# A change to a kernel

A Trainium2 kernel in raw Bass. Each change is traced through the code before it is run; then its result is given, and at the end why.

## The inputs

From the reference program:

~~~python
kernel_name = 'mk_gnn_ffn_d1_gnn_r8_753b46'
~~~

The reference program's inputs, by name, type and shape:

~~~text
x: float32 [6250, 256]
src: int32 [200000]
dst: int32 [200000]
L0_gnn_W_l: float32 [256, 256]
L0_gnn_b_l: float32 [256]
L0_gnn_W_r: float32 [256, 256]
L0_gnn_ln_gamma: float32 [256]
L0_gnn_ln_beta: float32 [256]
L0_ffn_gate_w: float32 [256, 8]
L0_ffn_gate_b: float32 [8]
L0_ffn_w1: float32 [8, 256, 1024]
L0_ffn_b1: float32 [8, 1024]
L0_ffn_w2: float32 [8, 1024, 256]
L0_ffn_b2: float32 [8, 256]
~~~

## The kernel

This version passes the check below. Parts that the changes do not touch are left out, as marked.

~~~python
from contextlib import ExitStack
import concourse.bass as bass
from concourse import mybir
F32 = mybir.dt.float32
I32 = mybir.dt.int32
F16 = mybir.dt.float16
ALU = mybir.AluOpType
ACT = mybir.ActivationFunctionType
AX = mybir.AxisListType
P = 128
N, D = 6250, 256
E = 200000
X, F = 8, 1024
CAP = -(-5 * N // (4 * X))
EPS = 1e-5
NT = -(-N // P)
# ... lines 17 to 19 left out
ROW = D + 4
PROB, TOKEN, RSTD, NMR = D, D + 1, D + 2, D + 3
NOBODY = 1 << 20
G = 8
PAIRS = (NT - 1) // (2 * G)
assert NT == PAIRS * 2 * G + 1
T = 14
assert T % 2 == 0
COLS = 6
BLOCK = P * COLS
SLOTS = 4
RUNS = -(-E // (BLOCK * SLOTS))
HALVES_T = 2 * T
PAD_RUNS = RUNS + HALVES_T
PADDED = PAD_RUNS * SLOTS * BLOCK
# ... lines 35 to 38 left out
CT = -(-E // (P * P))
NC = CT * P
GD = 8
NG = T * P // GD
TG = P // GD
# ... lines 44 to 49 stand in the diff
SCALE = 4096.0
GROW = 2 * D + 2
TOK_TILES = -(-CAP // P)
TOK_LAST = CAP - (TOK_TILES - 1) * P
# ... lines 54 to 58 left out
class Own:
    def __init__(self, eng, sem):
        self.eng, self.sem, self.n, self.off, self.per = eng, sem, 0, None, None
    def __call__(self, ins):
        ins.then_inc(self.sem, 1)
        self.n += 1
        return ins
    def wait(self):
        self.eng.wait_ge(self.sem, self.n if self.off is None else self.off + self.n)
    def wait_apart(self, passed):
        self.wait()
        self.eng.sem_inc(passed, 1)
# ... lines 71 to 75 left out
def groups(eng, body, own=None, per=0):
# ... lines 77 to 84 left out
class Ranges:
    def __init__(self, eng, name, count, highest):
        self.eng, self.highest = eng, highest
        self.regs = [eng.alloc_register(f"{name}{k}") for k in range(2 * count)]
    def load(self, row, first):
        self.eng.load(self.regs, row[0:1, bass.ds(first * 2, len(self.regs))])
    def __getitem__(self, k):
# ... lines 92 to 97 stand in the diff
def gnn_moe(nc, x, src, dst, w_l, b_l, w_r, gamma, beta, gate_w, gate_b, w1, b1, w2, b2, out):
    ctx = ExitStack()
    with ctx:
        def sb(name, shape, dt=F32):
            return ctx.enter_context(nc.sbuf_tensor(name, shape, dt))
        def ps(name, shape):
            return ctx.enter_context(nc.psum_tensor(name, shape, F32))
        def sem(name):
            return ctx.enter_context(nc.semaphore(name))
        xn_table = nc.dram_tensor("xn_table", (N, 2 * D), F16).ap()
        slot_table = nc.dram_tensor("slot_table", (X * CAP, ROW), F32).ap()
        src_table = nc.dram_tensor("src_table", (PADDED,), I32).ap()
# ... lines 110 to 120 stand in the diff
        sums_flat = sb("sums", [P, (NT + 1) * CNT])
        sums_from_one = sums_flat[:, :].rearrange("p (t d) -> p t d", t=NT + 1)
        sums = sums_from_one[:, 1:NT + 1, :]
        gath_flat = sb("gath", [P, SLOTS * COLS * GROW // 2])
        gath = gath_flat[:, :].bitcast(F16).rearrange("p (s k d) -> p s k d", s=SLOTS, k=COLS)
        chunk_ranges = gath_flat[:, 0:2 * NC].rearrange("p (q w t) -> p w t q", w=2, q=P)
        reached = gath_flat[:, 2 * NC:3 * NC]
        res_stage = gath_flat[:, 0:2 * G * D].rearrange("p (b g d) -> p b g d", b=2, g=G)
        stage_flat = sb("stage", [P, 2 * G * ROW])
# ... lines 130 to 138 stand in the diff
        ones16 = sb("ones16", [P, 2], F16)
        zeros16 = sb("zeros16", [P, P], F16)
        group_base = sb("group_base", [P, NG])
        group_edges = sb("group_edges", [P, 2, ROUNDS])
        group_span = sb("group_span", [P, 2, ROUNDS])
# ... lines 144 to 149 stand in the diff
        lane = sb("lane", [P, P])
        tile_base = sb("tile_base", [P, NT])
        w_l_gamma = sb("w_l_gamma", [P, DK * D + D])
        w_l_sb = w_l_gamma[:, 0:DK * D].rearrange("p (k d) -> p k d", k=DK)
# ... lines 154 to 161 left out
        src_ix = sb("src_ix", [P, SLOTS, COLS], I32)
        dst_ix = sb("dst_ix", [P, SLOTS, COLS], I32)
# ... lines 164 to 188 left out
        picked, score, descend, before, place = (route(k) for k in range(5))
# ... lines 190 to 213 left out
        pG = ps("pG", [P, 512])
        pD = pR[0]
        pH = [ps(f"pH{b}", [P, 512]) for b in range(2)]
        x_in, consts_in, b1_in, table_filled = (sem(s) for s in (
            "x_in", "consts_in", "b1_in", "table_filled"))
        pe_passed, dve_passed = sem("pe_passed"), sem("dve_passed")
        pool_consts = sem("pool_consts")
        pool_step = sem("pool_step")
        dve_step = sem("dve_step")
        high_ready, pieces_ready = sem("high_ready"), sem("pieces_ready")
        xn_ready, xn_stored, stage_free, xs_ready, transposed0, xT_sb0, r_ps0, r_sb0, r_biased, b1T_ps, b1T_sb = (
            sem(s) for s in ("xn_ready", "xn_stored", "stage_free", "xs_ready", "transposed0", "xT_sb0", "r_ps0",
                             "r_sb0", "r_biased", "b1T_ps", "b1T_sb"))
        pads_set, padded, chunks_in, spans_found, spans_stored, spans_in, pairs_found, pairs_stored, pairs_in = (
            sem(s) for s in ("pads_set", "padded", "chunks_in", "spans_found", "spans_stored", "spans_in", "pairs_found",
# ... lines 229 to 238 stand in the diff
        gathered = [sem(f"gathered{s}") for s in range(SLOTS)]
        slot_claimed, block_done, onehot_ready, rel_ready, sum_ps, sum_added = (sem(s) for s in (
            "slot_claimed", "block_done", "onehot_ready", "rel_ready", "sum_ps", "sum_added"))
        sums_ready, mean_ready, xT_ps2, xT_sb2, f_ps, f_sb, g_sb, x1_ready, x1_stored, x2_ready, gT_ps, gT_sb, gate_ps, gate_sb = (
            sem(s) for s in ("sums_ready", "mean_ready", "xT_ps2", "xT_sb2", "f_ps", "f_sb", "g_sb", "x1_ready", "x1_stored",
                             "x2_ready", "gT_ps", "gT_sb", "gate_ps", "gate_sb"))
        shifted, exped, picked_ready, counts_ps, slots_ready, dispatched = (sem(s) for s in (
            "shifted", "exped", "picked_ready", "counts_ps", "slots_ready", "dispatched"))
        weights_in = [sem(f"weights_in{b}") for b in range(2)]
        rows_in = [sem(f"rows_in{b}") for b in range(2)]
        in_normed, inT_ps, inT_sb, hid_ps, hid_sb, y_ps, y_taken, y_ready = (sem(s) for s in (
            "in_normed", "inT_ps", "inT_sb", "hid_ps", "hid_sb", "y_ps", "y_taken", "y_ready"))
        b1_set = sem("b1_set")
        scattered = [sem(f"scattered{b}") for b in range(2)]
        scatter_claimed, final_free, tail_cleared = (sem(s) for s in ("scatter_claimed", "final_free", "tail_cleared"))
# ... lines 254 to 256 left out
        def _(sp):
# ... lines 258 to 262 left out
            for w, at in enumerate((src_table, dst_table)):
                sp.dma_start(at[E:PADDED].rearrange("(p n) -> p n", p=PAD_P), pad_ix[:, w, :]).then_inc(padded, 16)
            sp.wait_ge(padded, 64)
            for at, of in ((dst_chunks, dst_table), (src_chunks, src_table)):
                sp.dma_start(at.bitcast(I32).rearrange("p (t e) -> p t e", t=CT),
                             of[0:NC * P].rearrange("(t p e) -> p t e", t=CT, p=P)).then_inc(chunks_in, 16)
# ... lines 269 to 277 left out
            sp.dma_start(gath_flat[:, 0:2 * NC], chunk_table.rearrange("(a c) -> a c", a=1).to_broadcast([P, 2 * NC])
                         ).then_inc(spans_in, 16)
            sp.wait_ge(pairs_found, 1)
            sp.dma_start(pair_table.rearrange("(r p c) -> p r c", r=ROUNDS, p=GP), pair_span[0:GP, :, :]
# ... lines 282 to 287 stand in the diff
                    sp.dma_start(xn_table[bass.ds(t0 * P, G * P), :].rearrange("(t p) d -> p t d", p=P),
                                 pieces[:, bass.ds(t0, G), :]).then_inc(xn_stored, 16)
                else:
                    sp.dma_start(xn_table[t0 * P:N, :], pieces[0:LAST, t0, :]).then_inc(xn_stored, 16)
                sp.wait_ge(transposed0, t0 + nt)
                sp.sem_inc(stage_free, 1)
                sp.wait_ge(r_biased, t0 + nt)
                sp.dma_start(rows_table[:, bass.ds(t0, nt), :], rows[:, bass.ds(t0, nt), 0:D]).then_inc(rows_spilled, 16)
                sp.wait_ge(res_biased, t0 + nt)
                sp.dma_start(res_table[:, bass.ds(t0, nt), :], res_stage[:, b, 0:nt, :]).then_inc(res_spilled, 16)
# ... lines 298 to 303 stand in the diff
            with sp.Fori(0, all_runs) as k:
                for s in range(SLOTS):
                    sp.wait_ge(block_done, k * SLOTS + s + 1)
                    for at, of in ((src_ix, src_table), (dst_ix, dst_table)):
# ... lines 308 to 313 stand in the diff
                    sp.dma_start(out[bass.ds(t0 * P, G * P), :].rearrange("(t p) d -> p t d", p=P),
                                 rows[:, bass.ds(t0, G), 0:D]).then_inc(x1_stored, 16)
                else:
                    sp.dma_start(out[t0 * P:N, :], rows[0:LAST, t0, 0:D]).then_inc(x1_stored, 16)
# ... lines 318 to 323 left out
            def load_rows(e, b):
                first = e * CAP
# ... lines 326 to 329 left out
                sp.dma_start(slot_rows[b][0:TOK_LAST, TOK_TILES - 1, :],
                             slot_table[bass.ds(first + full, TOK_LAST), :]).then_inc(rows_in[b], 16)
# ... lines 332 to 346 left out
        def _(pool):
# ... lines 348 to 374 left out
            nc.gpsimd.memset(fill[:, TOKEN:TOKEN + 1].bitcast(I32), NOBODY).then_inc(fill_ready, 1)
            def biases(t0, nt, b, g):
                pool.wait_ge(xs_ready, g + 1)
                v = rows[:, bass.ds(t0, nt), 0:D]
                nc.gpsimd.tensor_tensor(v, v, beta_sb[:, :].unsqueeze(1).to_broadcast([P, nt, D]),
                                        ALU.add).then_inc(r_biased, nt)
                pool.wait_ge(r_sb0, t0 + nt + 2)
                v = res_stage[:, b, 0:nt, :]
                nc.gpsimd.tensor_tensor(v, v, b_l_sb[:, :].unsqueeze(1).to_broadcast([P, nt, D]),
                                        ALU.add).then_inc(res_biased, nt)
# ... lines 385 to 387 left out
            for s in range(SLOTS):
                nc.gpsimd.memset(gath[:, s, :, 2 * D:2 * D + 1], 1.0).then_inc(fill_ready, 1)
            pool.wait_ge(xn_stored, 16 * (2 * PAIRS + 1))
            pool.wait_ge(ranges_ready, 1)
            all_runs = pool.value_load(meta[0:1, 2:3], min_val=1, max_val=PAD_RUNS)
            with pool.Fori(0, all_runs) as k:
                for s in range(SLOTS):
                    pool.wait_ge(index_in[s], k * 32 + 32)
                    pool.sem_inc(slot_claimed, 1)
                    for c in range(COLS):
# ... lines 398 to 403 stand in the diff
                n = P if t < NT - 1 else LAST
                nc.gpsimd.indirect_dma_start(
                    slot_table, bass.IndirectOffsetOnAxis(ap=slot_ix[0:n, t:t + 1], axis=0), rows[0:n, t, :], None,
                    bounds_check=X * CAP - 1, oob_is_err=False).then_inc(dispatched, 16)
            pool.wait_ge(x1_stored, 16 * (2 * PAIRS + 1))
            with pool.Fori(0, X // 2) as i:
                for b in range(2):
                    for m in range(TOK_TILES):
# ... lines 412 to 415 left out
                        pool.sem_inc(scatter_claimed, 1)
# ... lines 417 to 420 left out
                        pool.sem_inc(final_free, 1)
        @block.tensor
        def _(pe):
            def transpose_rows(at, of, n, ready, at_rows=P):
                for k in range(DK):
                    last = nc.tensor.transpose(at[:, k * P:k * P + n], of[0:n, k * P:(k + 1) * P], ident[0:n, 0:n])
                return last.then_inc(ready, 1)
            def linear(at, of, w, ready):
                for k in range(DK):
                    last = nc.tensor.matmul(at[:, 0:D], of[:, k * P:(k + 1) * P], w[:, k, :],
                                            start=(k == 0), stop=(k == DK - 1))
                return last.then_inc(ready, 1)
            pe.wait_ge(pool_consts, 10)
            pe.wait_ge(b1_in, 16)
            nc.tensor.transpose(pG[:, 0:X * FK], b1_rows[:, :], ident[0:X * FK, 0:X * FK]).then_inc(b1T_ps, 1)
# ... lines 436 to 451 left out
            for q in range(COL_COPIES):
                if q >= 2:
                    pe.wait_ge(cols_sb, q - 1)
                elif q == 0:
                    pe.wait_ge(xT_sb0, NT + 2)
                for k in range(4 * q, min(4 * q + 4, 2 * CT)):
# ... lines 458 to 465 stand in the diff
            pe.wait_ge(empty_counts, 1)
            first_run = pe.value_load(meta[0:1, 0:1], min_val=0, max_val=RUNS - 1)
            more_runs = pe.value_load(meta[0:1, 1:2], min_val=1, max_val=RUNS)
            group_pairs = Ranges(pe, "pe_pairs", TG // 2, NC // 2)
            block_tiles = Ranges(pe, "pe_tiles", SLOTS, NT)
            def count_group(g, q):
                c = q % 2
# ... lines 473 to 499 stand in the diff
                        nc.tensor.matmul(pS[:, 0:CNT], onehot[:, c, :], gath[:, s, c, D:D + CNT],
                                         start=(c == 0), stop=False)
                        last = nc.tensor.matmul(pS[:, 0:D], onehot[:, c, :], gath[:, s, c, 0:D],
                                                start=False, stop=(c == COLS - 1))
                    last.then_inc(sum_ps, 1)
                nc.tensor.matmul(pT[0][:, 0:1], zeros16[:, :], ones16[:, 0:1], start=True, stop=True
                                 ).then_inc(block_done, 1)
            nc.tensor.matmul(pS[:, 0:CNT], zeros16[:, :], lane16[:, 0:CNT], start=True, stop=True).then_inc(sum_ps, 1)
            with pe.Fori(0, T // 2) as i:
                for tb in range(2):
                    for u in range(TG // 2):
                        g = i * (2 * TG) + tb * TG + 2 * u
                        k = i * 4 + tb * 2 + u // SLOTS
                        if u % SLOTS == 0:
                            group_pairs.load(pair_row, g)
                            block_tiles.load(range_row, run_of(nc, first_run, k) * SLOTS)
                        count_group(g, 2 * u)
                        count_group(g + 1, 2 * u + 1)
                        if u == 0:
# ... lines 519 to 525 stand in the diff
            sum_sources(1, range(NT))
# ... lines 527 to 533 stand in the diff
                    if j < nt:
                        pe.wait_ge(xT_sb2, t0 + j + 1)
                        if j < 2:
                            pe.wait_ge(gT_sb, t0 + 2)
                        pe.wait_ge(mean_ready, t0 + j + 1)
                        transpose_rows(pT[j % 2], stage[:, b, j, 0:D], P, xT_ps2)
                    if j > 0:
                        pe.wait_ge(xT_sb2, t0 + j + 2)
                        pe.wait_ge(f_sb, t0 + j)
                        linear(pR[(j - 1) % 2], xT[:, (j - 1) % 2, :], w_l_sb, f_ps)
                for j in range(nt + 1):
# ... lines 545 to 548 left out
                    if j > 0:
# ... lines 550 to 552 left out
                        for k in range(DK):
                            last = nc.tensor.matmul(pG[:, (j - 1) * X:j * X], xT[:, (j - 1) % 2, k * P:(k + 1) * P],
                                                    gate_w_sb[:, k, :], start=(k == 0), stop=(k == DK - 1))
                        last.then_inc(gate_ps, 1)
# ... lines 557 to 560 left out
            nc.tensor.matmul(pR[1][:, 0:n8], ones[:, :], flat, start=True, stop=True).then_inc(counts_ps, 1)
            with pe.Fori(0, X // 2) as i:
                for b in range(2):
# ... lines 564 to 571 left out
                    for h, (c0, cn) in enumerate(HALVES):
                        for f in range(FK):
                            u = h * FK + f
                            pe.wait_ge(hid_sb, i * (4 * FK) + b * 2 * FK + u + 1)
                            for k in range(DK):
                                last = nc.tensor.matmul(pH[u % 2][:, 0:cn], w1_sb[b][:, k, f * P:(f + 1) * P],
                                                        inT[:, k, c0:c0 + cn], start=(k == 0), stop=(k == DK - 1))
                            last.then_inc(hid_ps, 1)
                    for m in range(TOK_TILES):
# ... lines 581 to 585 left out
                        pe.wait_ge(y_taken, tok0 + m + 1)
                        for f in range(FK):
                            last = nc.tensor.matmul(pR[m % 2][0:n, 0:D], hidden[:, f, m * P:m * P + n],
                                                    w2_sb[b][:, f, :], start=(f == 0), stop=(f == FK - 1))
                        last.then_inc(y_ps, 1)
        @block.scalar
        def _(act):
# ... lines 593 to 600 left out
            act.dma_start(slot_table[0:full * P, :].rearrange("(p t) d -> p t d", p=P),
                          fill[:, :].unsqueeze(1).to_broadcast([P, full, ROW])).then_inc(table_filled, 16)
            act.dma_start(slot_table[full * P:X * CAP, :], fill[0:X * CAP - full * P, :]).then_inc(table_filled, 16)
            for free, n in ((res_free, 2), (tile_summed, 1), (sums_taken, 1), (xT_sb0, 2), (r_sb0, 2), (xT_sb2, 2), (gT_sb, 2), (gate_sb, 1), (inT_sb, 2), (hid_sb, 2)):
                act.sem_inc(free, n)
            act.wait_ge(b1T_ps, 1)
            nc.scalar.copy(b1_sb[:, :], pG[:, 0:X * FK]).then_inc(b1T_sb, 1)
            def group0(t0, nt, b, g):
                act.wait_ge(xn_ready, t0 + nt)
                act.sem_inc(act_passed, 1)
                nc.scalar.activation(pieces[:, bass.ds(t0, nt), 0:D], stage[:, b, 0:nt, 0:D], ACT.Copy,
                                     scale=SCALE).then_inc(high_ready, 1)
                for j in range(nt + 1):
                    if j < nt:
                        act.wait_ge(transposed0, t0 + j + 1)
                        act.wait_ge(r_ps0, t0 + j + 1)
                        nc.scalar.copy(xT[:, j % 2, :], pT[j % 2][:, 0:D]).then_inc(xT_sb0, 1)
# ... lines 618 to 623 left out
            act.sem_inc(r_ps0, 2)
            groups(act, group0)
            act.wait_ge(stage_free, 2 + 2 * PAIRS + 1)
            for q in range(COL_COPIES):
                act.wait_ge(cols_ps, q + 1)
                n = min(4, 2 * CT - 4 * q) * P
                nc.scalar.copy(edge_cols[:, 4 * q * P:4 * q * P + n], pT[q % 2][:, 0:n]).then_inc(cols_sb, 1)
            act.wait_ge(rows_spilled, 16 * (2 * PAIRS + 1))
            with act.Fori(0, T // 2) as i:
                for tb in range(2):
# ... lines 634 to 642 stand in the diff
                    act.sem_inc(act_passed, 1)
                    at = sums_from_one[:, bass.ds(i * 2 + tb, 1), :].rearrange("p a d -> p (a d)")
                    nc.scalar.activation(at[:, D:CNT], pG[:, 0:1], ACT.Copy, scale=COUNT_SCALE)
                    nc.scalar.activation(at[:, 0:D], pD[:, 0:D], ACT.Copy, scale=COUNT_SCALE).then_inc(sums_taken, 1)
            act.wait_ge(tile_summed, T + 2)
            nc.scalar.activation(sums_from_one[:, T, D:CNT], pG[:, 0:1], ACT.Copy, scale=COUNT_SCALE)
            nc.scalar.activation(sums_from_one[:, T, 0:D], pD[:, 0:D], ACT.Copy,
                                 scale=COUNT_SCALE).then_inc(sums_taken, 1)
# ... lines 651 to 655 left out
            act.sem_inc(f_ps, 2)
            act.sem_inc(gate_ps, 2)
            act.wait_ge(sums_ready, 1)
            def group2(t0, nt, b, g):
                def mean(j):
                    nc.scalar.activation(stage[:, b, j, 0:D],
                                         sums[:, bass.ds(t0 + j, 1), 0:D].rearrange("p a d -> p (a d)"), ACT.Copy,
                                         scale=rdeg[:, bass.ds(t0 + j, 1)]).then_inc(mean_ready, 1)
                mean(0)
                for j in range(nt + 2):
                    if j + 1 < nt:
                        mean(j + 1)
                    if j < nt:
# ... lines 669 to 672 left out
                        nc.scalar.copy(xT[:, j % 2, :], pT[j % 2][:, 0:D]).then_inc(xT_sb2, 1)
                    if j > 1:
                        act.wait_ge(f_sb, t0 + j + 1)
                        v = resid[:, bass.ds(t0 + j - 2, 1), :].rearrange("p a d -> p (a d)")
                        nc.scalar.activation(v, v, ACT.Gelu).then_inc(g_sb, 1)
                for j in range(nt):
                    act.wait_ge(gT_ps, t0 + j + 1)
                    act.wait_ge(gate_ps, t0 + j + 1)
                    nc.scalar.copy(xT[:, j % 2, :], pT[j % 2][:, 0:D]).then_inc(gT_sb, 1)
                act.wait_ge(gate_ps, t0 + nt + 2)
                nc.scalar.copy(logits[:, bass.ds(t0, nt), :],
                               pG[:, 0:nt * X].rearrange("p (t e) -> p t e", e=X)).then_inc(gate_sb, 1)
# ... lines 685 to 689 left out
            act.sem_inc(hid_ps, 2)
            with act.Fori(0, X // 2) as i:
                for b in range(2):
# ... lines 693 to 701 left out
                    nc.scalar.copy(b1_now[:, b, :], b1_sb[:, bass.ds(i * (2 * FK) + b * FK, FK)]).then_inc(b1_set, 1)
                    act.wait_ge(b1_set, i * 2 + b + 1)
                    for h, (c0, cn) in enumerate(HALVES):
                        for f in range(FK):
                            u = h * FK + f
                            act.wait_ge(hid_ps, i * (4 * FK) + b * 2 * FK + u + 3)
                            if u == 0:
                                act.wait_ge(y_ps, tok0 + 1)
                            nc.scalar.activation(hidden[:, f, c0:c0 + cn], pH[u % 2][:, 0:cn], ACT.Relu,
                                                 bias=b1_now[:, b, f:f + 1]).then_inc(hid_sb, 1)
# ... lines 712 to 718 stand in the diff
                v, y, w = var[:, 0:nt], rs[:, 0:nt], nt_[:, 0:nt]
                own(nc.vector.tensor_scalar(v, mv[:, 0:nt, 1], EPS, None, ALU.add))
                own.wait()
                own(nc.vector.tensor_scalar(w.bitcast(I32), v.bitcast(I32), 1, None, ALU.logical_shift_right))
# ... lines 723 to 735 left out
            def moments(views):
                dve.sem_inc(dve_passed, 1)
                for j, v in enumerate(views):
                    own(nc.vector.bn_stats(bn[:, j, :], v))
                own.wait_apart(dve_passed)
# ... lines 741 to 755 left out
            nc.vector.engine_nop().then_inc(spans_found, 1)
# ... lines 757 to 802 left out
            blocks = SLOTS * RUNS
            spans = range_row[:, :].rearrange("p (b c) -> p b c", c=2)
# ... lines 805 to 809 left out
            for w, op in enumerate((ALU.min, ALU.max)):
                own(nc.vector.tensor_copy(in_cols(reached[0:1, :]), chunk_ranges[0:1, w, :, :]))
                own.wait()
                own(nc.vector.tensor_reduce(at_block, reached[0:1, 0:blocks * COLS].rearrange(
                    "p (b c) -> p b c", c=COLS), AX.X, op))
                own.wait()
                own(nc.vector.tensor_copy(spans[:, 0:blocks, w], at_block))
                own.wait()
            own(nc.vector.tensor_scalar(spans[:, 0:blocks, :], spans[:, 0:blocks, :], 7, None, ALU.logical_shift_right))
# ... lines 819 to 824 stand in the diff
            own(nc.vector.tensor_reduce(top, reached[0:1, 0:blocks * COLS].rearrange(
                "p (r c) -> p r c", r=RUNS), AX.X, ALU.max))
            own(nc.vector.tensor_scalar(back_up, count_up[0:1, 0:RUNS], -float(NC - RUNS), None, ALU.add))
            own.wait()
            own(nc.vector.scalar_tensor_tensor(seen, top, float(T * P), back_up, ALU.is_ge, ALU.mult))
# ... lines 830 to 844 left out
            nc.vector.engine_nop().then_inc(ranges_ready, 1)
            dve.wait_ge(x_in, 16 * 7)
            def group0(t0, nt, b, g):
                moments([tile_rows(t0 + j) for j in range(nt)])
                rsqrt(nt)
                dve.wait_ge(stage_free, g + 1)
                for j in range(nt):
                    nc.vector.tensor_scalar(stage[:, b, j, 0:D], tile_rows(t0 + j), rs[:, j:j + 1], nmr[:, j:j + 1],
                                            ALU.mult, ALU.add).then_inc(xn_ready, 1)
                dve.wait_ge(xn_ready, t0 + nt)
                v = rows[:, bass.ds(t0, nt), 0:D]
                nc.vector.tensor_tensor(v, v, stage[:, b, 0:nt, 0:D], ALU.add).then_inc(xs_ready, 1)
                dve.wait_ge(high_ready, g + 1)
                dve.sem_inc(dve_passed, 1)
                nc.vector.scalar_tensor_tensor(pieces[:, bass.ds(t0, nt), D:2 * D], stage[:, b, 0:nt, 0:D], SCALE,
                                               pieces[:, bass.ds(t0, nt), 0:D], ALU.mult, ALU.subtract
                                               ).then_inc(pieces_ready, nt)
            groups(dve, group0, own, 2 * (2 * G + RSQRT_STEPS))
            dve.wait_ge(cols_sb, COL_COPIES)
# ... lines 864 to 871 stand in the diff
            dve.wait_ge(pairs_in, 16)
            dve.wait_ge(fill_ready, 1 + SLOTS)
            first_run = dve.value_load(meta[0:1, 0:1], min_val=0, max_val=RUNS - 1)
            more_runs = dve.value_load(meta[0:1, 1:2], min_val=1, max_val=RUNS)
            group_pairs = Ranges(dve, "dve_pairs", TG // 2, NC // 2)
# ... lines 877 to 902 stand in the diff
                    dve.wait_ge(sum_ps, n)
                    v = sums[:, bass.ds(dve.snap(summed, min_val=0, max_val=NT - 1), 1), :].rearrange("p a d -> p (a d)")
                    nc.vector.tensor_tensor(v, v, pS[:, 0:CNT], ALU.add).then_inc(sum_added, 1)
                    nc.vector.tensor_scalar(dst_rel[:, :], dst_ix[:, s, :], tile_base[:, bass.ds(t, 1)], None,
                                            ALU.subtract).then_inc(rel_ready, 1)
                    dve.wait_ge(rel_ready, n)
                    nc.vector.tensor_tensor(onehot[:, :, :], lane[:, :].unsqueeze(1).to_broadcast([P, COLS, P]),
                                            dst_rel[:, :].unsqueeze(2).to_broadcast([P, COLS, P]),
# ... lines 911 to 917 stand in the diff
                    for u in range(TG // 2):
                        g = i * (2 * TG) + tb * TG + 2 * u
                        k = i * 4 + tb * 2 + u // SLOTS
                        if u % SLOTS == 0:
                            group_pairs.load(pair_row, g)
# ... lines 923 to 941 stand in the diff
            own.wait()
            own(nc.vector.reciprocal(rdeg[:, :], rdeg[:, :]))
            own.wait()
            nc.vector.tensor_scalar(rdeg[:, :], rdeg[:, :], 1.0 / SCALE, None, ALU.mult).then_inc(sums_ready, 1)
            dve.wait_ge(sums_ready, 1)
            def group2(t0, nt, b, g):
                for j in range(nt):
                    dve.wait_ge(f_ps, t0 + j + 3)
                    nc.vector.tensor_tensor(tile_res(t0 + j), pR[j % 2][:, 0:D], tile_res(t0 + j),
                                            ALU.add).then_inc(f_sb, 1)
# ... lines 952 to 966 left out
                for j in range(nt):
                    nc.vector.tensor_scalar(stage[:, b, j, 0:D], tile_rows(t0 + j), rs[:, j:j + 1], nmr[:, j:j + 1],
                                            ALU.mult, ALU.add).then_inc(x2_ready, 1)
                nc.vector.engine_nop().then_inc(x1_ready, 1)
# ... lines 971 to 974 left out
            largest, best, total, where, over, keep = (small[:, k, :] for k in range(6))
# ... lines 976 to 982 left out
            nc.vector.tensor_tensor(before, logits[:, :, :], wide(largest), ALU.subtract).then_inc(shifted, 1)
# ... lines 984 to 989 left out
            nc.vector.tensor_tensor(picked, descend, wide(best), ALU.is_equal).then_inc(picked_ready, 1)
# ... lines 991 to 1028 left out
            nc.vector.engine_nop().then_inc(slots_ready, 1)
            HUGE = 3.4028234e38
            def norm_rows(i, b):
                tok0 = i * (2 * TOK_TILES) + b * TOK_TILES
                dve.wait_ge(rows_in[b], i * 32 + 32)
                for m in range(TOK_TILES):
# ... lines 1035 to 1037 left out
                    nc.vector.tensor_scalar(normed[m % 2][0:n, :], r[0:n, m, 0:D], r[0:n, m, RSTD:RSTD + 1],
                                            r[0:n, m, NMR:NMR + 1], ALU.mult, ALU.add).then_inc(in_normed, 1)
# ... lines 1040 to 1083 left out
~~~

## The check

Each version is built for the chip and then run in the instruction-level simulator with its race detector on. The run must end, and the outputs must be finite and agree with the reference within bounds. A version can fail by a data race, a semaphore race, a deadlock, NaN or inf, wrong values, a read of memory that it has not written, or a refusal by the build. The simulator fills memory that was never written with NaN and refuses most reads of bytes that still belong to an earlier tile. The race detector takes semaphore waits and drains, with what follows from them, as order. Queue order serves between TensorE's matmuls and transposes, except in the row-tile case below; on another engine it does not order a compute instruction's write after an earlier compute instruction's read, whatever the distance. It also counts as data races, when nothing orders them, two engines on one PSUM bank and 32-partition quadrant, reads included; two matmuls from different row tiles of one tiling mode into one bank and quadrant; and two Pool instructions in which different Q7 cores both read or both write the same 16 partitions, the cores being counted from each operand's start partition. A wait on an engine's compute instruction covers its earlier compute instructions. Most reads of SBUF or PSUM bytes last written under another tensor's name are refused, padding included.

## Change 1, to the kernel above

~~~diff
--- before.py
+++ after.py
@@ -44,6 +44,9 @@
 GW = GD * NT
 ROUNDS = -(-NG // P)
 GP = NG // ROUNDS
+RING = 8
+assert NT * P + RING * (P + GW) <= NT * ROW
+MOST = 2048.0
 assert NG == ROUNDS * GP and NC * P <= PADDED and GW <= 512
 COUNT_SCALE = 16.0
 CNT = D + 1
@@ -92,6 +95,9 @@
         lo, hi = self.regs[2 * k:2 * k + 2]
         return (self.eng.snap(lo, min_val=0, max_val=self.highest - 1),
                 self.eng.snap(hi, min_val=1, max_val=self.highest))
+def block_of(nc, first_block, j):
+    return nc.s_assert_within(first_block + j, 0, PAD_RUNS * SLOTS - 1, skip_runtime_bounds_check_because=(
+        "either the last of all blocks alone or the blocks from 0 to SLOTS * RUNS - 1"))
 def run_of(nc, first_run, k):
     return nc.s_assert_within(first_run + k, 0, PAD_RUNS - 1, skip_runtime_bounds_check_because=(
         "the runs are first_run + at most max(RUNS - first_run, HALVES_T + 1) - 1, with first_run < RUNS"))
@@ -110,11 +116,14 @@
         dst_table = nc.dram_tensor("dst_table", (PADDED,), I32).ap()
         chunk_table = nc.dram_tensor("chunk_table", (2 * NC,), F32).ap()
         pair_table = nc.dram_tensor("pair_table", (NG * 2,), I32).ap()
+        range_table = nc.dram_tensor("range_table", (2 * SLOTS * PAD_RUNS,), I32).ap()
         rows_table = nc.dram_tensor("rows_table", (P, NT, D), F32).ap()
         res_table = nc.dram_tensor("res_table", (P, NT, D), F32).ap()
         rows_flat = sb("rows", [P, NT * ROW])
         rows = rows_flat[:, :].rearrange("p (t d) -> p t d", t=NT)
-        counts = rows_flat[:, 0:2 * NT * P].bitcast(F16).rearrange("p (b c h d) -> p b c h d", b=2, c=2, h=NT)
+        counts = rows_flat[:, 0:NT * P].bitcast(F16).rearrange("p (b h d) -> p b h d", b=2, h=NT)
+        ring = rows_flat[:, NT * P:NT * P + RING * (P + GW)].bitcast(F16).rearrange(
+            "p (r h w) -> p r h w", r=RING, h=2)
         res = sb("res", [P, NT * D])
         resid = res[:, :].rearrange("p (t d) -> p t d", t=NT)
         pieces = res[:, :].bitcast(F16).rearrange("p (t d) -> p t d", t=NT)
@@ -130,9 +139,9 @@
         stage = stage_flat[:, :].rearrange("p (b g d) -> p b g d", b=2, g=G)
         edge_cols = stage_flat[:, 0:2 * NC]
         lane_col, key_col = edge_cols[:, 0:NC], edge_cols[:, NC:2 * NC]
-        hot = stage_flat[:, 2 * NC:2 * NC + P + GW].bitcast(F16)
-        src_hot = [hot[:, h * P:(h + 1) * P] for h in range(2)]
-        key_hot = [hot[:, 2 * P + h * GW:2 * P + (h + 1) * GW] for h in range(2)]
+        def hots(pair, h):
+            v = ring[:, bass.ds(pair & (RING - 1), 1), h, :].rearrange("p a w -> p (a w)")
+            return v[:, 0:P], v[:, P:P + GW]
         pad_ix = stage_flat[0:PAD_P, 0:2 * PAD_N].bitcast(I32).rearrange("p (w n) -> p w n", w=2)
         onehot = sb("onehot", [P, COLS, P], F16)
         lane16 = sb("lane16", [P, GW], F16)
@@ -144,6 +153,10 @@
         pair_span = sb("pair_span", [P, ROUNDS, 2], I32)
         chunk_span = sb("chunk_span", [P, 2, CT])
         meta = sb("meta", [1, 4], I32)
+        again = sb("again", [1, 2], I32)
+        lane_edges = sb("lane_edges", [P, NG])
+        lanes_now = sb("lanes_now", [P, 2, TG])
+        over_sb = sb("over", [P, 4])
         ident = sb("ident", [P, P])
         upper = sb("upper", [P, P])
         ones = sb("ones", [P, P])
@@ -229,10 +242,14 @@
                              "pairs_stored", "pairs_in"))
         fill_ready, rows_spilled, res_spilled, res_biased, ranges_ready, tail_xs = (sem(s) for s in (
             "fill_ready", "rows_spilled", "res_spilled", "res_biased", "ranges_ready", "tail_xs"))
-        cols_ps, cols_sb, hots_ready, chunk_used, counts_ps1, high_counts, counts_taken, tile_summed, sums_taken = (
-            sem(s) for s in ("cols_ps", "cols_sb", "hots_ready", "chunk_used", "counts_ps1", "high_counts",
+        cols_ps, cols_sb, hots_ready, pair_used, counts_ps1, counts_taken, tile_summed, sums_taken = (
+            sem(s) for s in ("cols_ps", "cols_sb", "hots_ready", "pair_used", "counts_ps1",
                              "counts_taken", "tile_summed", "sums_taken"))
+        lanes_kept = sem("lanes_kept")
+        sp_passed, ranges_found = sem("sp_passed"), sem("ranges_found")
         res_free, all_added, w_l_in = sem("res_free"), sem("all_added"), sem("w_l_in")
+        ranges_saved, ranges_back, over_found, over_ps, again_ready = (sem(s) for s in (
+            "ranges_saved", "ranges_back", "over_found", "over_ps", "again_ready"))
         empty_counts, back, sums_cleared, act_passed = (sem(s) for s in (
             "empty_counts", "back", "sums_cleared", "act_passed"))
         index_in = [sem(f"index_in{s}") for s in range(SLOTS)]
@@ -282,6 +299,8 @@
                          ).then_inc(pairs_stored, 16)
             sp.wait_ge(pairs_stored, 16)
             sp.dma_start(pair_row[:, :], pair_table.rearrange("(a c) -> a c", a=1)).then_inc(pairs_in, 16)
+            sp.wait_ge(ranges_found, 1)
+            sp.dma_start(range_table.rearrange("(a c) -> a c", a=1), range_row).then_inc(ranges_saved, 16)
             def store_xn(t0, nt, b, g):
                 sp.wait_ge(pieces_ready, t0 + nt)
                 if nt == G:
@@ -298,6 +317,7 @@
                 sp.wait_ge(res_spilled, g * 16 + 16)
                 sp.sem_inc(res_free, 1)
             groups(sp, store_xn)
+            sp.wait_ge(ranges_saved, 16)
             sp.wait_ge(ranges_ready, 1)
             first_run = sp.value_load(meta[0:1, 0:1], min_val=0, max_val=RUNS - 1)
             all_runs = sp.value_load(meta[0:1, 2:3], min_val=1, max_val=PAD_RUNS)
@@ -308,6 +328,17 @@
                         sp.dma_start(at[:, s, :],
                                      of[bass.ds(run_of(nc, first_run, k) * (SLOTS * BLOCK) + s * BLOCK, BLOCK)
                                         ].rearrange("(p k) -> p k", k=COLS)).then_inc(index_in[s], 16)
+            sp.wait_ge(block_done, all_runs * SLOTS + SLOTS)
+            sp.sem_inc(sp_passed, 1)
+            sp.dma_start(range_row, range_table.rearrange("(a c) -> a c", a=1)).then_inc(ranges_back, 16)
+            sp.wait_ge(again_ready, 1)
+            first_block = sp.value_load(again[0:1, 0:1], min_val=0, max_val=PAD_RUNS * SLOTS - 1)
+            blocks_again = sp.value_load(again[0:1, 1:2], min_val=1, max_val=SLOTS * RUNS)
+            with sp.Fori(0, blocks_again) as j:
+                sp.wait_ge(block_done, all_runs * SLOTS + SLOTS + j)
+                for at, of in ((src_ix, src_table), (dst_ix, dst_table)):
+                    sp.dma_start(at[:, 0, :], of[bass.ds(block_of(nc, first_block, j) * BLOCK, BLOCK)
+                                                 ].rearrange("(p k) -> p k", k=COLS)).then_inc(index_in[0], 16)
             def store_x1(t0, nt, b, g):
                 sp.wait_ge(x1_ready, g + 1)
                 if nt == G:
@@ -398,6 +429,15 @@
                         nc.gpsimd.indirect_dma_start(
                             gath[:, s, c, 0:2 * D], None, xn_table,
                             bass.IndirectOffsetOnAxis(ap=src_ix[:, s, c:c + 1], axis=0)).then_inc(gathered[s], 16)
+            pool.wait_ge(again_ready, 1)
+            blocks_again = pool.value_load(again[0:1, 1:2], min_val=1, max_val=SLOTS * RUNS)
+            with pool.Fori(0, blocks_again) as j:
+                pool.wait_ge(index_in[0], all_runs * 32 + j * 32 + 32)
+                pool.sem_inc(slot_claimed, 1)
+                for c in range(COLS):
+                    nc.gpsimd.indirect_dma_start(
+                        gath[:, 0, c, 0:2 * D], None, xn_table,
+                        bass.IndirectOffsetOnAxis(ap=src_ix[:, 0, c:c + 1], axis=0)).then_inc(gathered[0], 16)
             pool.wait_ge(slots_ready, 2)
             pool.wait_ge(table_filled, 32)
             for t in range(NT):
@@ -458,8 +498,8 @@
                     last = nc.tensor.transpose(pT[q % 2][:, (k % 4) * P:(k % 4 + 1) * P],
                                                lane_key_f[:, k * P:(k + 1) * P], ident[:, :])
                 last.then_inc(cols_ps, 1)
-            chunk, item = pe.alloc_register("pe_chunk"), pe.alloc_register("pe_item")
-            pe.reg_mov(chunk, 0)
+            pair, item = pe.alloc_register("pe_pair"), pe.alloc_register("pe_item")
+            pe.reg_mov(pair, 0)
             pe.reg_mov(item, 0)
             pe.wait_ge(pairs_in, 16)
             pe.wait_ge(r_sb0, NT + 2)
@@ -473,27 +513,29 @@
                 pe.wait_ge(counts_taken, g + 1)
                 nc.tensor.matmul(pH[c][:, 0:GW], zeros16[:, :], lane16[:, :], start=True, stop=False)
                 with pe.Fori(*group_pairs[q % (TG // 2)]):
+                    pe.reg_add(pair, pair, 1)
+                    n = pe.snap(pair, min_val=1)
+                    pe.wait_ge(hots_ready, n)
+                    pe.sem_inc(pe_passed, 1)
                     for h in range(2):
-                        pe.reg_add(chunk, chunk, 1)
-                        pe.wait_ge(hots_ready, pe.snap(chunk))
-                        nc.tensor.matmul(pH[c][:, 0:GW], src_hot[h], key_hot[h], start=False, stop=False
-                                         ).then_inc(chunk_used, 1)
+                        src_hot, key_hot = hots(n, h)
+                        last = nc.tensor.matmul(pH[c][:, 0:GW], src_hot, key_hot, start=False, stop=False)
+                    last.then_inc(pair_used, 1)
                 nc.tensor.matmul(pH[c][:, 0:GW], zeros16[:, :], lane16[:, :], start=False, stop=True
                                  ).then_inc(counts_ps1, 1)
             def sum_sources(b, sources):
                 for h in sources:
-                    for part in range(2):
-                        first, last = h == 0 and part == 0, h == NT - 1 and part == 1
-                        of = counts[:, b, part, h, :]
-                        nc.tensor.matmul(pG[:, 0:1], of, ones16[:, 0:1], start=first, stop=last)
-                        nc.tensor.matmul(pD[:, 0:D], of, pieces[:, h, D:2 * D], start=first, stop=False)
-                        done = nc.tensor.matmul(pD[:, 0:D], of, pieces[:, h, 0:D], start=False, stop=last)
+                    first, last = h == 0, h == NT - 1
+                    of = counts[:, b, h, :]
+                    nc.tensor.matmul(pG[:, 0:1], of, ones16[:, 0:1], start=first, stop=last)
+                    nc.tensor.matmul(pD[:, 0:D], of, pieces[:, h, D:2 * D], start=first, stop=False)
+                    done = nc.tensor.matmul(pD[:, 0:D], of, pieces[:, h, 0:D], start=False, stop=last)
                 if h == NT - 1:
                     done.then_inc(tile_summed, 1)
-            def sum_block(s, k):
+            def sum_block(s, k, tiles):
                 pe.wait_ge(gathered[s], k * (16 * COLS) + 16 * COLS)
                 pe.sem_inc(pe_passed, 1)
-                with pe.Fori(*block_tiles[s]):
+                with pe.Fori(*tiles):
                     pe.reg_add(item, item, 1)
                     pe.wait_ge(onehot_ready, pe.snap(item))
                     for c in range(COLS):
@@ -519,7 +561,7 @@
                             pe.wait_ge(counts_taken, i * (2 * TG) + tb * TG + 2)
                             pe.wait_ge(sums_taken, i * 2 + tb + 1)
                         sum_sources(1 - tb, SOURCES[2 * u])
-                        sum_block(u % SLOTS, k)
+                        sum_block(u % SLOTS, k, block_tiles[u % SLOTS])
                         sum_sources(1 - tb, SOURCES[2 * u + 1])
             pe.wait_ge(counts_taken, NG + 2)
             pe.wait_ge(sums_taken, T + 1)
@@ -527,7 +569,17 @@
             with pe.Fori(0, more_runs) as k:
                 block_tiles.load(range_row, run_of(nc, first_run, k + HALVES_T) * SLOTS)
                 for s in range(SLOTS):
-                    sum_block(s, k + HALVES_T)
+                    sum_block(s, k + HALVES_T, block_tiles[s])
+            pe.wait_ge(over_found, 1)
+            nc.tensor.matmul(pG[:, 0:1], ones[:, :], over_sb[:, 0:1], start=True, stop=True).then_inc(over_ps, 1)
+            pe.wait_ge(again_ready, 1)
+            all_runs = pe.value_load(meta[0:1, 2:3], min_val=1, max_val=PAD_RUNS)
+            first_block = pe.value_load(again[0:1, 0:1], min_val=0, max_val=PAD_RUNS * SLOTS - 1)
+            blocks_again = pe.value_load(again[0:1, 1:2], min_val=1, max_val=SLOTS * RUNS)
+            one_block = Ranges(pe, "pe_again", 1, NT)
+            with pe.Fori(0, blocks_again) as j:
+                one_block.load(range_row, block_of(nc, first_block, j))
+                sum_block(0, all_runs + j, one_block[0])
             pe.wait_ge(w_l_in, 32)
             def group2(t0, nt, b, g):
                 for j in range(nt + 1):
@@ -634,9 +686,14 @@
                     act.wait_ge(tile_summed, i * 2 + tb + 1)
                     for q in range(TG):
                         act.wait_ge(counts_ps1, i * (2 * TG) + tb * TG + q + 1)
-                        nc.scalar.activation(counts[:, tb, 0, :, q * GD:(q + 1) * GD].rearrange("p h d -> p d h"),
+                        nc.scalar.activation(counts[:, tb, :, q * GD:(q + 1) * GD].rearrange("p h d -> p d h"),
                                              pH[q % 2][:, 0:GW].rearrange("p (d h) -> p d h", d=GD), ACT.Copy,
-                                             scale=1.0 / COUNT_SCALE).then_inc(high_counts, 1)
+                                             scale=1.0 / COUNT_SCALE, accum_out=lanes_now[:, tb, q:q + 1]
+                                             ).then_inc(counts_taken, 1)
+                    act.wait_ge(counts_taken, i * (2 * TG) + tb * TG + TG + 2)
+                    act.sem_inc(act_passed, 1)
+                    nc.scalar.copy(lane_edges[:, bass.ds(i * (2 * TG) + tb * TG, TG)], lanes_now[:, tb, :]
+                                   ).then_inc(lanes_kept, 1)
                     act.wait_ge(tile_summed, i * 2 + tb + 2)
                     if tb == 0:
                         act.wait_ge(sums_cleared, 1)
@@ -712,7 +769,7 @@
         @block.vector
         def _(dve):
             own = Own(dve, dve_step)
-            for free, n in ((stage_free, 2), (block_done, SLOTS), (sum_added, 1), (chunk_used, 2), (counts_taken, 2), (f_sb, 2), (y_taken, 2), (y_ps, 1),
+            for free, n in ((stage_free, 2), (block_done, SLOTS), (sum_added, 1), (pair_used, RING), (counts_taken, 2), (f_sb, 2), (y_taken, 2), (y_ps, 1),
                             (final_free, 2)):
                 dve.sem_inc(free, n)
             def rsqrt(nt):
@@ -819,6 +876,8 @@
             own.wait()
             own(nc.vector.tensor_scalar(spans[:, 0:blocks, 1], spans[:, 0:blocks, 1], 1.0, None, ALU.add))
             own.wait()
+            nc.vector.engine_nop().then_inc(ranges_found, 1)
+            dve.wait_ge(ranges_saved, 16)
             for w in range(2):
                 own(nc.vector.tensor_scalar(spans[:, 0:blocks, w], spans[:, 0:blocks, w], float(T + w),
                                             float(NT - 1 + w), ALU.max, ALU.min))
@@ -864,8 +923,8 @@
             dve.wait_ge(res_biased, NT)
             nc.vector.memset(sums_flat[:, :], 0.0).then_inc(sums_cleared, 1)
             dve.wait_ge(sums_cleared, 1)
-            chunk, item = dve.alloc_register("dve_chunk"), dve.alloc_register("dve_item")
-            dve.reg_mov(chunk, 0)
+            counted, item = dve.alloc_register("dve_pair"), dve.alloc_register("dve_item")
+            dve.reg_mov(counted, 0)
             dve.reg_mov(item, 0)
             summed = dve.alloc_register("dve_summed")
             dve.reg_mov(summed, T)
@@ -877,26 +936,21 @@
             block_tiles = Ranges(dve, "dve_tiles", SLOTS, NT)
             def one_hots(g, q):
                 with dve.Fori(*group_pairs[q % (TG // 2)]) as pair:
+                    dve.reg_add(counted, counted, 1)
+                    n = dve.snap(counted, min_val=1)
+                    dve.wait_ge(pair_used, n)
+                    dve.sem_inc(dve_passed, 1)
                     for h in range(2):
-                        dve.reg_add(chunk, chunk, 1)
-                        dve.wait_ge(chunk_used, dve.snap(chunk))
-                        dve.sem_inc(dve_passed, 1)
-                        nc.vector.tensor_scalar(src_hot[h], lane16[:, 0:P], lane_col[:, bass.ds(pair * 2 + h, 1)], None,
+                        src_hot, key_hot = hots(n, h)
+                        nc.vector.tensor_scalar(src_hot, lane16[:, 0:P], lane_col[:, bass.ds(pair * 2 + h, 1)], None,
                                                 ALU.is_equal)
-                        nc.vector.tensor_scalar(key_hot[h], lane16[:, :], key_col[:, bass.ds(pair * 2 + h, 1)],
-                                                group_base[:, bass.ds(g, 1)], ALU.subtract, ALU.is_equal
-                                                ).then_inc(hots_ready, 1)
-            def low_counts(g, tb, q):
-                dve.wait_ge(high_counts, g + 1)
-                nc.vector.scalar_tensor_tensor(
-                    counts[:, tb, 1, :, q * GD:(q + 1) * GD].rearrange("p h d -> p d h"),
-                    pH[q % 2][:, 0:GW].rearrange("p (d h) -> p d h", d=GD), 1.0 / COUNT_SCALE,
-                    counts[:, tb, 0, :, q * GD:(q + 1) * GD].rearrange("p h d -> p d h"),
-                    ALU.mult, ALU.subtract).then_inc(counts_taken, 1)
-            def sum_block(s, k):
+                        last = nc.vector.tensor_scalar(key_hot, lane16[:, :], key_col[:, bass.ds(pair * 2 + h, 1)],
+                                                       group_base[:, bass.ds(g, 1)], ALU.subtract, ALU.is_equal)
+                    last.then_inc(hots_ready, 1)
+            def sum_block(s, k, tiles):
                 dve.wait_ge(index_in[s], k * 32 + 32)
                 dve.sem_inc(dve_passed, 1)
-                with dve.Fori(*block_tiles[s]) as t:
+                with dve.Fori(*tiles) as t:
                     dve.reg_add(item, item, 1)
                     n = dve.snap(item)
                     dve.wait_ge(sum_added, n)
@@ -911,7 +965,7 @@
                                             ALU.is_equal).then_inc(onehot_ready, 1)
                     dve.reg_mov(summed, t)
             dve.wait_ge(rows_spilled, 16 * (2 * PAIRS + 1))
-            nc.vector.memset(rows_flat[:, NT * P:2 * NT * P], 0.0).then_inc(empty_counts, 1)
+            nc.vector.memset(rows_flat[:, NT * P // 2:NT * P], 0.0).then_inc(empty_counts, 1)
             dve.wait_ge(empty_counts, 1)
             with dve.Fori(0, T // 2) as i:
                 for tb in range(2):
@@ -923,19 +977,51 @@
                             block_tiles.load(range_row, run_of(nc, first_run, k) * SLOTS)
                         one_hots(g, 2 * u)
                         one_hots(g + 1, 2 * u + 1)
-                        low_counts(g, tb, 2 * u)
-                        sum_block(u % SLOTS, k)
-                        low_counts(g + 1, tb, 2 * u + 1)
+                        sum_block(u % SLOTS, k, block_tiles[u % SLOTS])
             with dve.Fori(0, more_runs) as k:
                 block_tiles.load(range_row, run_of(nc, first_run, k + HALVES_T) * SLOTS)
                 for s in range(SLOTS):
-                    sum_block(s, k + HALVES_T)
+                    sum_block(s, k + HALVES_T, block_tiles[s])
+            dve.wait_ge(sums_taken, T + 2)
+            dve.wait_ge(lanes_kept, T)
+            own(nc.vector.tensor_reduce(over_sb[:, 1:2], lane_edges[:, :], AX.X, ALU.max))
+            own.wait()
+            nc.vector.tensor_scalar(over_sb[:, 0:1], over_sb[:, 1:2], MOST / COUNT_SCALE, None, ALU.is_gt
+                                    ).then_inc(over_found, 1)
+            dve.wait_ge(over_ps, 1)
+            own(nc.vector.tensor_scalar(over_sb[:, 1:2], pG[:, 0:1], 1.0, None, ALU.min))
+            own.wait()
+            own(nc.vector.tensor_scalar(over_sb[:, 2:3], over_sb[:, 1:2], -1.0, 1.0, ALU.mult, ALU.add))
+            own.wait()
+            own(nc.vector.tensor_scalar(over_sb[0:1, 3:4], over_sb[0:1, 1:2], float(SLOTS * RUNS - 1), 1.0,
+                                        ALU.mult, ALU.add))
+            own(nc.vector.tensor_scalar(over_sb[0:1, 1:2], over_sb[0:1, 2:3], float(PAD_RUNS * SLOTS - 1), None, ALU.mult))
+            own.wait()
+            own(nc.vector.tensor_copy(again[:, 0:1], over_sb[0:1, 1:2]))
+            own(nc.vector.tensor_copy(again[:, 1:2], over_sb[0:1, 3:4]))
+            dve.wait_ge(ranges_back, 16)
+            for w in range(2):
+                own(nc.vector.tensor_scalar(spans[:, :, w], spans[:, :, w], float(T - 1 + w), None, ALU.min))
+            own.wait()
+            nc.vector.engine_nop().then_inc(again_ready, 1)
+            v = sums_flat[:, CNT:(T + 1) * CNT]
+            dve.wait_ge(sum_added, dve.snap(item) + 1)
+            dve.sem_inc(dve_passed, 1)
+            own(nc.vector.tensor_scalar(v, v, over_sb[:, 2:3], None, ALU.mult))
+            own.wait()
+            dve.wait_ge(again_ready, 1)
+            all_runs = dve.value_load(meta[0:1, 2:3], min_val=1, max_val=PAD_RUNS)
+            first_block = dve.value_load(again[0:1, 0:1], min_val=0, max_val=PAD_RUNS * SLOTS - 1)
+            blocks_again = dve.value_load(again[0:1, 1:2], min_val=1, max_val=SLOTS * RUNS)
+            one_block = Ranges(dve, "dve_again", 1, NT)
+            with dve.Fori(0, blocks_again) as j:
+                one_block.load(range_row, block_of(nc, first_block, j))
+                sum_block(0, all_runs + j, one_block[0])
             dve.wait_ge(sum_added, dve.snap(item) + 1)
             dve.wait_ge(sum_ps, dve.snap(item) + 1)
             v = sums[:, bass.ds(dve.snap(summed, min_val=0, max_val=NT - 1), 1), :].rearrange("p a d -> p (a d)")
             nc.vector.tensor_tensor(v, v, pS[:, 0:CNT], ALU.add).then_inc(all_added, 1)
             dve.wait_ge(all_added, 1)
-            dve.wait_ge(sums_taken, T + 2)
             dve.wait_ge(back, 32)
             dve.wait_ge(w_l_in, 32)
             own(nc.vector.tensor_scalar(rdeg[:, :], sums[:, :, D], 1.0, None, ALU.max))
~~~

### Trace

1. Hunks in order.
- Constants: RING=8, MOST=2048, and a size assert.
- `block_of` added. `range_table` added in DRAM.
- `counts` becomes one f16 part per buffer; `ring` sits in `rows_flat` behind it.
- `hots(pair, h)` replaces the single `hot` pair in `stage_flat`.
- New SBUF: `again`, `lane_edges`, `lanes_now`, `over_sb`.
- Semaphores: `pair_used` for `chunk_used`, no `high_counts`; new `lanes_kept`, `sp_passed`, `ranges_found`, `ranges_saved`, `ranges_back`, `over_found`, `over_ps`, `again_ready`.
- SP: saves and restores `range_row`, and loads indices for a repeat loop. Pool: gathers for that loop.
- PE: one wait per pair, a single-part `sum_sources`, `sum_block` taking `tiles`, an over-matmul into pG, a repeat loop.
- ACT: `accum_out`, and a copy into `lane_edges`.
- DVE: ring one-hots, `low_counts` removed, a smaller memset, the overflow decision, clamping, scaling, a repeat loop.

2. Sizes. NT=49, GW=392. `counts` has 6272 words = 12544 f16 = 2x49x128. The ring has 8*520=4160 words = 8320 f16 = 8x2x520. The end is 10432, below 49*260=12740. Buffer b=1 of counts is words 3136 to 6272, which is exactly what `memset(rows_flat[:, NT * P // 2:NT * P]` clears. The pass for tile 0 therefore reads zeros through `sum_sources(1 - tb, ...)`.

3. Ring. Can DVE overwrite a slot that PE still reads? `pair_used` starts at 8. Pair 1 uses slot 1 and waits for 1. Pair 9 uses slot 1 and waits for 9, which is 8 plus PE's increment for pair 1. Pair 17 waits for 17. PE waits `hots_ready >= n`, incremented on the last of four DVE writes, and that covers the three before it. `last.then_inc(pair_used, 1)` covers both matmuls. The ring may run eight pairs ahead while PE is in `sum_block`; DVE's `sum_block` needs only PE work that DVE has already fed, so no cycle appears.

4. Ring against the old `rows` data. The first ring write follows `dve.wait_ge(rows_spilled, 16 * (2 * PAIRS + 1))`, and SP issues those spills after `r_biased`. The reload of rows counted by `back` is in left-out lines and is not guessed at. PE's last `sum_sources` follows every ring read, so `tile_summed` T+2 covers them.

5. `counts_taken`. The waits removed with `low_counts` are those on `high_counts`. PE still waits g+1: group 2 needs 3, which is the initial 2 plus ACT's first. ACT's increment sits on the only reader of pH. For tile 0 ACT waits TG+2=18 before reading `lanes_now`, with 2+16 available. For the last, i=6 and tb=1, it waits 192+16+16+2=226, which is 2+224. The read after write is closed.

6. `lanes_now` write after read: the copy for (0,0) reads half 0, and the activations of (1,0) rewrite it. Between them ACT waits `counts_taken` 34 for (0,1), met by activations issued after the copy, and such a wait covers the copy. Thus this pair is ordered. The last `lane_edges` index is 208+16=224=NG.

7. The accumulator holds the sum of counts/16 along the free dimension, as the Trainium skill's "ScalarE activation tables" page describes the accumulator output. The threshold is 2048/16=128. A lane total of at most 2048 keeps each integer count exact in f16. The values agree with the purpose.

8. Saving `range_row`: `ranges_found` follows `own.wait()`, SP stores, and DVE waits `ranges_saved` 16 before clamping. For the restore, SP waits `block_done >= all_runs * SLOTS + SLOTS`, the initial 4 plus every block. Each block has at least one tile since the clamps give lo<=NT-1 and hi>=T+1, so DVE's register loads precede a `onehot_ready` that PE consumed. The restore is ordered.

9. Decision block, instruction by instruction. `tensor_reduce` writes column 1 of `over_sb`, then comes a wait. `is_gt` reads column 1, writes column 0 and raises `over_found`. PE multiplies and raises `over_ps`; DVE waits for it, which covers the read of column 1 before the `min` rewrites it. ACT's pG reads ended under `sums_taken` T+2, so pG is free for that matmul and for the DVE read.

10. After `min` and a wait, column 2 is written from column 1, then a wait. Next stands `own(nc.vector.tensor_scalar(over_sb[0:1, 3:4], over_sb[0:1, 1:2], float(SLOTS * RUNS - 1), ...))`, a read of partition 0, column 1. The very next instruction is `own(nc.vector.tensor_scalar(over_sb[0:1, 1:2], over_sb[0:1, 2:3], ...))`, a write of the same four bytes. Is there a wait between them? `Own.__call__` only does `ins.then_inc(self.sem, 1)` and counts; it never waits. The single `own.wait()` stands after the second. The check states that on an engine other than TensorE queue order does not order a compute instruction's write after an earlier compute instruction's read, whatever the distance. The later wait covers both instructions only after both have run. Nothing orders this pair.

11. Could another route order it? No semaphore wait, drain or loop edge lies between the two lines. The operands overlap exactly, and both instructions run unconditionally whatever the overflow result. Numerically the read would probably come first: with no overflow, column 3 becomes 1 and column 1 becomes PAD_RUNS*SLOTS-1. So the fault is one of ordering rather than of value.

12. Remaining places. `again` is copied after the wait, and the `own.wait()` before `again_ready` covers it. The scale range `CNT:(T+1)*CNT` is tiles 0 to 13, after ACT's writes. In the repeat loop, SP's wait for j=0 is `all_runs*4+4`, then one more per block. Pool waits `all_runs*32+32`, matching two DMAs of 16. PE's `gathered[0]` target is (all_runs+j+1)*96, matching six gathers. The counts balance. The initial contents of the pad entries in `range_row` are in left-out lines.

13. Weighing. The ring, the counts and the repeat loop hold up. The adjacent read and write of `over_sb[0:1, 1:2]` is unordered on every run that reaches it, and nothing earlier was found that stops the run. The forecast is a data race reported at that pair. What remains uncertain is whether the builder takes `pair & (RING - 1)` and `accum_out` with Copy, on which the printed lines show no refusal.

Verdict before the run: it fails with a data race (chance of passing: 6 in 100).

### Result

The version failed with a data race.

~~~text
RaceCondition: Single-core race (core 0)
WRITE(over) without proper synchronization with prior op READ(over) which is DVE instruction #3381, but this WRITE is only synchronized with DVE instructions through #3380.
Prior Instruction I-10308 : DVE TensorScalarPtr wait:S[dve_step]>=261 out=[dt.float32@over_set+3:[[4, 1], [1, 1]]] in=[dt.float32@over_set+1:[[4, 1], [1, 1]], 263, 1] op0=AluOpType.mult reverse0=False op1=AluOpType.add reverse1=False apply_transpose=False is_tensor_scalar_addr=False is_scalar_tensor_tensor=False is_tensor_tensor_scan=False negate_second_output=False  update:S[dve_step]++1
Current Instruction I-10309 : DVE TensorScalarPtr out=[dt.float32@over_set+1:[[4, 1], [1, 1]]] in=[dt.float32@over_set+2:[[4, 1], [1, 1]], 375] op0=AluOpType.mult reverse0=False op1=AluOpType.bypass reverse1=False apply_transpose=False is_tensor_scalar_addr=False is_scalar_tensor_tensor=False is_tensor_tensor_scan=False negate_second_output=False  update:S[dve_step]++1
~~~

## Trying a fix

Step 10 found it: the READ is DVE instruction #3381, filling column 3 of `over_sb` from `over_set+1`; I-10309 writes `over_set+1` with no wait, synchronized only through #3380. The repair needs one `own.wait()` between them. No other printed pair shows this slip.

~~~diff
--- before.py
+++ after.py
@@ -996,4 +996,5 @@
             own(nc.vector.tensor_scalar(over_sb[0:1, 3:4], over_sb[0:1, 1:2], float(SLOTS * RUNS - 1), 1.0,
                                         ALU.mult, ALU.add))
+            own.wait()
             own(nc.vector.tensor_scalar(over_sb[0:1, 1:2], over_sb[0:1, 2:3], float(PAD_RUNS * SLOTS - 1), None, ALU.mult))
             own.wait()
~~~

The added wait asks `dve_step` for the count that the column 3 instruction raises, so the read has completed before column 1 is rewritten. It adds no increment, so every later `own` count stands, and the awaited increment comes from an instruction already issued. The risk lies behind the first fault: the repeat loop has not been shown to run clean, and the pad entries of `range_row` and the pad indices come from left-out lines. The printed counts there balance, so a pass is likely. Chance of passing: 87 in 100.

The patched version passed the check.

The pass confirms that the missing wait was the reported fault and that no second one stood behind it in the simulator; the patched version was not run on a chip. The wait cures the fault by supplying the missing order. A separate destination would serve as well, such as column 0 of `over_sb`, whose read by PE `over_ps` already covers. The run took one outcome of the decision, so the other is not proven.

## Why change 1 failed

The deciding rule is the check's: on an engine other than TensorE, queue order does not order a compute instruction's write after an earlier compute instruction's read, even when the two are adjacent. `Own.__call__` adds an increment and no wait. Nothing protected these lines before the change, because `over_sb` and its scratch columns came with it.

On a chip harm is unlikely (not run). The Trainium skill's "VectorE: DVE Perf Modes" page measures stale same-engine reads after writes, not writes overtaking earlier reads. The "TensorE: Matmul & The Clock Gate" page calls the DVE queue strict FIFO. That points to an objection of the checker only.

The trace in hindsight. Step 10 decided it by naming the pair of instructions and the missing wait; step 11 ruled out another order. Recounted: the ring end 10432 against 12740, the `counts_taken` target 226, 208+16=224=NG as the end of the last `lane_edges` slice, and 96 per gathered block all hold. Step 6 calls 224 the last index; it is the end of the slice, and the last index is 223. In step 8 the bounds lo<=NT-1 and hi>=T+1 do not alone give a block one tile: a range with hi above lo keeps at least one because the two clamps have the same bounds shifted by one. The pass of the patched version also settles the doubts of step 13: `pair & (RING - 1)` and `accum_out` with Copy are built and run. Step 4 (the reload counted by `back`) and step 12 (the pad entries of `range_row`) rested on left-out lines, and the pass raises no fault there in the simulator.

To carry over. Where a change adds instructions on one engine other than TensorE that reuse scratch bytes, check each write against every earlier read of those bytes as well as each read against its producer, and look for order from waits or drains, direct or through another engine, even when the two are adjacent.
